# A change to a kernel

A Trainium2 kernel in Tile for eight cores. Each change is traced through the code before it is run; then its result is given, and at the end why.

## The inputs

From the reference program:

~~~python
kernel_name = 'mk_seq_postln_d1_jaxref_r4_9c2f24'
_drawn_inputs = setup_float32
def setup_float32(seed: int=0):
    np.random.seed(seed)
    _w = jnp.asarray
    def _L0_attn_setup():
        import jax, jax.numpy as jnp
        import numpy as np
        D_MODEL = 256
        NUM_HEADS = 16
        BATCH = 2
        SEQ = 512
        def _trunc_normal(key, shape, std):
            return jax.random.truncated_normal(key, -3.0, 3.0, shape, dtype=jnp.float32) * std
        key = jax.random.key(0)
        kx, kq, kk, kv, ko = jax.random.split(key, 5)
        std = (2.0 / (D_MODEL + D_MODEL)) ** 0.5
        return {'X': jax.random.normal(kx, (BATCH, SEQ, D_MODEL), dtype=jnp.float32), 'q_proj': _trunc_normal(kq, (D_MODEL, D_MODEL), std), 'k_proj': _trunc_normal(kk, (D_MODEL, D_MODEL), std), 'v_proj': _trunc_normal(kv, (D_MODEL, D_MODEL), std), 'o_proj': _trunc_normal(ko, (D_MODEL, D_MODEL), std)}
    _L0_attn_in = _L0_attn_setup()
    def _L0_ffn_setup():
        import jax, jax.numpy as jnp
        import numpy as np
        NUM_HEADS = 16
        TOP_K = 2
        key = jax.random.key(0)
        ks = jax.random.split(key, 5)
        B, S, D, E = (4, 512, 256, 8)
        scale = 0.02
        return {'x': jax.random.normal(ks[0], (B, S, D), dtype=jnp.float32), 'W_qkv': jax.random.normal(ks[1], (D, 3 * D), dtype=jnp.float32) * scale, 'b_qkv': jnp.zeros((3 * D,), dtype=jnp.float32), 'W_gate': jax.random.normal(ks[2], (D, E), dtype=jnp.float32) * scale, 'b_gate': jnp.zeros((E,), dtype=jnp.float32), 'W_experts': jax.random.normal(ks[3], (E, D, D), dtype=jnp.float32) * scale, 'b_experts': jnp.zeros((E, D), dtype=jnp.float32)}
    _L0_ffn_in = _L0_ffn_setup()
    _d = {'L0_attn_X': _L0_attn_in['X'], 'L0_attn_q_proj': _L0_attn_in['q_proj'], 'L0_attn_k_proj': _L0_attn_in['k_proj'], 'L0_attn_v_proj': _L0_attn_in['v_proj'], 'L0_attn_o_proj': _L0_attn_in['o_proj'], 'L0_ffn_W_qkv': _L0_ffn_in['W_qkv'], 'L0_ffn_b_qkv': _L0_ffn_in['b_qkv'], 'L0_ffn_W_gate': _L0_ffn_in['W_gate'], 'L0_ffn_b_gate': _L0_ffn_in['b_gate'], 'L0_ffn_W_experts': _L0_ffn_in['W_experts'], 'L0_ffn_b_experts': _L0_ffn_in['b_experts']}
    _x0 = _d['L0_attn_X']
    _d['L0_attn_X'] = jax.random.normal(jax.random.fold_in(jax.random.key(0), 1), (4, 2048, 256), dtype=_x0.dtype)
    del _x0
    return _d
def setup_float32(seed=0):
    import zlib
    import numpy as np
    out = dict(_drawn_inputs(seed))
    spreads = {'L0_ffn_b_qkv': (0.0, 0.1), 'L0_ffn_b_gate': (0.0, 0.1), 'L0_ffn_b_experts': (0.0, 0.33)}
    factors = {'L0_ffn_W_qkv': 4.558}
    for name, (base, spread) in spreads.items():
        noise = np.random.default_rng([zlib.crc32(name.encode()), seed]).standard_normal(out[name].shape)
        drawn = base * np.exp(spread * noise) if base else spread * noise
        out[name] = jnp.asarray(drawn.astype(out[name].dtype))
    for name, factor in factors.items():
        out[name] = (out[name] * factor).astype(out[name].dtype)
    return out
def setup_inputs():
    return {k: jnp.asarray(v).astype(jnp.bfloat16) for k, v in setup_float32(0).items()}
~~~

## The kernel

This version passes the check below.

~~~python
import numpy as np
import concourse.bass as bass
from concourse import mybir
from concourse.kernels.custom_comms.subchip_allgather import tile_subchip_allgather
BF = mybir.dt.bfloat16
F32 = mybir.dt.float32
U32 = mybir.dt.uint32
AF = mybir.ActivationFunctionType
ALU = mybir.AluOpType
AX = mybir.AxisListType
PSUM = bass.MemoryType.PSUM
NPBF = mybir.dt.np(BF)
BIG = 30000.0
EPS = 1e-5
SCALE = 0.25
ONES2 = 0x3F803F80
LAG = 2
SLOT = 1815
def input_shard_spec():
    return {"L0_attn_X": (("core_a", "core_b"), None, None)}
class Lane:
    def __init__(self):
        self.q, self.hold = [], 0
    def add(self, cols, dve, name, fn):
        self.q.append((cols, dve, name, fn))
class Stream:
    def __init__(self, nc, ps, pp, lanes, done):
        self.nc, self.ps, self.pp, self.lanes, self.done = nc, ps, pp, lanes, done
        self.slot, self.pend, self.free, self.credit = 0, [], 0.0, 0.0
    def step(self, lane, at):
        cols, dve, name, fn = lane.q.pop(0)
        fn()
        self.done.add(name)
        pe = cols * 0.833 + (107 if cols else 0)
        self.credit -= pe
        self.free = max(self.free, at) + pe + dve + 250
    def need(self, name):
        if name is None or name in self.done:
            return
        lane = next(l for l in self.lanes if any(x[2] == name for x in l.q))
        while name not in self.done:
            self.step(lane, self.slot * SLOT)
    def bg(self, off):
        at = self.slot * SLOT + off
        if self.free > at + 150 or self.credit < 250:
            return
        for lane in self.lanes:
            if lane.q and lane.hold <= self.slot:
                self.step(lane, at)
                return
    def run(self, u):
        nc = self.nc
        for n in u["need"]:
            self.need(n)
        s = [self.ps.tile([128, 1024], F32, name="s", tag="s") for _ in range(2)]
        p = self.pp.tile([128, 2048], BF, name="p", tag="p")
        u["qk"](s)
        w = u["width"]
        for i in range(2):
            if w == 512:
                nc.scalar.activation(p[:, i * 1024:(i + 1) * 1024], s[i][:], AF.Exp, scale=SCALE)
            else:
                nc.scalar.activation(p[:, i * 1024:(i + 1) * 1024].rearrange("p (b c) -> p b c", b=2)[:, :, 0:w],
                                     s[i][:].rearrange("p (b c) -> p b c", b=2)[:, :, 0:w], AF.Exp, scale=SCALE)
        u["mask"](p)
        self.credit = min(max(self.credit, -300) + 740, 900)
        self.free = min(self.free, self.slot * SLOT + 600)
        self.pend.append((self.slot, u, p))
        self.bg(540)
        self.pv(self.slot - LAG)
        self.bg(1500)
        self.slot += 1
    def pv(self, upto, force=False):
        closed = False
        while self.pend and self.pend[0][0] <= upto:
            _, u, p = self.pend[0]
            if u["first"] and closed and not force:
                break
            self.pend.pop(0)
            for n in u["vneed"]:
                self.need(n)
            u["pv"](p)
            if u["done"]:
                u["done"]()
                closed = True
    def finish(self):
        while self.pend:
            self.pv(self.slot, True)
def kernel(tc, ins, outs):
    nc = tc.nc
    X = ins["L0_attn_X"]
    out = outs[0]
    ident = np.eye(128)
    ak = np.zeros((8, 128))
    kind = np.zeros((8, 1024))
    qind = np.zeros((2, 8, 1024))
    for j in range(8):
        for h in range(4):
            ak[j, 32 * h + 16 + j] = 1.0
        kind[j, j * 128:(j + 1) * 128] = 1.0
        qind[0, j, j * 128:(j + 1) * 128] = -BIG
    c_id = nc.inline_tensor(ident.astype(NPBF), name="c_id")
    kaug_d = np.zeros((128, 1024))
    qaug_d = np.zeros((2, 128, 1024))
    for h in range(4):
        kaug_d[32 * h + 16:32 * h + 24] = kind
        qaug_d[:, 32 * h + 16:32 * h + 24] = qind
    c_kaug = nc.inline_tensor(kaug_d.astype(NPBF), name="c_kaug")
    c_qaug = nc.inline_tensor(qaug_d.astype(NPBF), name="c_qaug")
    c_aug = nc.inline_tensor(np.concatenate([ak, kind[:, 0:512]], 1).astype(NPBF), name="c_aug")
    c_qind = nc.inline_tensor(qind.astype(NPBF), name="c_qind")
    c_iota = nc.inline_tensor(np.tile(np.arange(8.0), (128, 1)).astype(np.float32), name="c_iota")
    ag_in = [nc.dram_tensor(f"ag_in{i}", [512, 256], BF) for i in range(2)]
    ag_out = [nc.dram_tensor(f"ag_out{i}", [2, 512, 256], BF) for i in range(2)]
    urgent, prep, chain, fill = Lane(), Lane(), Lane(), Lane()
    done = set()
    with (
        tc.tile_pool(name="c", bufs=1) as cp,
        tc.tile_pool(name="p", bufs=LAG + 2) as pp,
        tc.tile_pool(name="w", bufs=2) as wp,
        tc.tile_pool(name="s", bufs=3, space=PSUM) as ps,
        tc.tile_pool(name="a", bufs=1, space=PSUM) as pa,
        tc.tile_pool(name="m", bufs=1, space=PSUM) as pm,
        tc.manual_schedule(),
    ):
        stream = Stream(nc, ps, pp, [urgent, prep, chain, fill], done)
        def const(shape, dt, name, tag=None):
            return cp.tile(shape, dt, name=name, tag=tag or name)
        def bank(dt=F32, n=512, name="m"):
            return pm.tile([128, n], dt, name=name, tag="m")
        idb = const([128, 128], BF, "idb")
        xs = [const([128, 8, 256], BF, f"xs{t}") for t in range(2)]
        xv = X[0].rearrange("(j t p) d -> t p j d", t=2, p=128)
        wq = const([128, 2, 256], BF, "wq")
        wk = const([128, 2, 256], BF, "wk")
        wv = const([128, 2, 256], BF, "wv")
        wo = const([128, 2, 256], BF, "wo")
        def wload(eng, t, name):
            eng.dma_start(out=t[:], in_=ins[name].rearrange("(r p) d -> p r d", p=128))
        nc.sync.dma_start(out=idb[:], in_=c_id[:])
        wload(nc.scalar, wk, "L0_attn_k_proj")
        wload(nc.scalar, wq, "L0_attn_q_proj")
        pid = nc.sync.partition_id()
        half = nc.sync.snap(pid % 2)
        who = [half, 1 - half]
        def xload(t, j0):
            nc.sync.dma_start(
                out=xs[t][:, j0:j0 + 4, :],
                in_=xv[bass.ds(who[t], 1), :, j0:j0 + 4, :].rearrange("o p j d -> p (o j) d"))
        xload(0, 0)
        xload(1, 0)
        aug = const([8, 640], BF, "aug")
        nc.scalar.dma_start(out=aug[:], in_=c_aug[:])
        ak_s, kind_s = aug[:, 0:128], aug[:, 128:640]
        wload(nc.scalar, wv, "L0_attn_v_proj")
        qind_s = const([8, 512], BF, "qind_s")
        nc.sync.dma_start(out=qind_s[:], in_=c_qind[bass.ds(half, 1), :, 0:512].rearrange("o j q -> j (o q)"))
        kaug = const([128, 1024], BF, "kaug")
        nc.scalar.dma_start(out=kaug[:], in_=c_kaug[:])
        qaug = const([128, 1024], BF, "qaug")
        nc.sync.dma_start(out=qaug[:], in_=c_qaug[bass.ds(half, 1)].rearrange("o r q -> r (o q)"))
        xload(0, 4)
        xload(1, 4)
        wload(nc.sync, wo, "L0_attn_o_proj")
        wqkv = const([128, 2, 768], BF, "wqkv")
        nc.sync.dma_start(out=wqkv[:], in_=ins["L0_ffn_W_qkv"].rearrange("(r p) f -> p r f", p=128))
        bqkv_r = const([1, 768], BF, "bqkv_r")
        nc.sync.dma_start(out=bqkv_r[:], in_=ins["L0_ffn_b_qkv"].rearrange("(o f) -> o f", o=1))
        bg_r = const([1, 8], BF, "bg_r")
        nc.sync.dma_start(out=bg_r[:], in_=ins["L0_ffn_b_gate"].rearrange("(o f) -> o f", o=1))
        wg = const([128, 2, 8], BF, "wg")
        nc.sync.dma_start(out=wg[:], in_=ins["L0_ffn_W_gate"].rearrange("(r p) e -> p r e", p=128))
        iota8 = const([128, 8], F32, "iota8")
        nc.sync.dma_start(out=iota8[:], in_=c_iota[:])
        be_s = const([8, 256], BF, "be_s")
        nc.sync.dma_start(out=be_s[:], in_=ins["L0_ffn_b_experts"][:])
        we = const([128, 2, 8, 256], BF, "we")
        for r in range(2):
            nc.sync.dma_start(out=we[:, r], in_=ins["L0_ffn_W_experts"].rearrange("e (r p) f -> r p e f", p=128)[r])
        wkT = const([128, 2, 16, 32], BF, "wkT")
        wqT = const([128, 2, 16, 32], BF, "wqT")
        wq2 = const([128, 2, 16, 32], BF, "wq2")
        wk2 = const([128, 2, 16, 32], BF, "wk2")
        b2r = const([1, 2, 16, 32], BF, "b2r")
        V1 = const([128, 2, 8, 16, 32], BF, "V1")
        V2 = const([128, 16, 16, 32], BF, "V2")
        ones_r = const([1, 128], BF, "ones_r")
        neghalf = const([128, 8], F32, "neghalf")
        warm = const([128, 512], BF, "warm")
        def u32(ap):
            return ap.bitcast(U32)
        nc.gpsimd.memset(u32(warm[:]), 0)
        for t in (wkT, wqT):
            nc.vector.memset(u32(t[:].rearrange("p k h c -> p (k h) c")[:, :, 16:32]), 0)
        for t in range(2):
            nc.vector.memset(u32(V1[:, t, 0:4].rearrange("p j h c -> p (j h) c")[:, :, 16:32]), ONES2)
        nc.gpsimd.memset(ones_r[:], 1.0)
        nc.gpsimd.memset(neghalf[:], -0.5)
        for t in range(2):
            nc.gpsimd.memset(u32(V1[:, t, 4:8].rearrange("p j h c -> p (j h) c")[:, :, 16:32]), ONES2)
        for t in (wq2, wk2):
            nc.gpsimd.memset(u32(t[:].rearrange("p k h c -> p (k h) c")[:, :, 16:32]), 0)
        nc.gpsimd.memset(u32(b2r[:].rearrange("p k h c -> p (k h c)")), 0)
        nc.gpsimd.memset(u32(V2[:].rearrange("p k h c -> p (k h) c")[:, :, 16:32]), ONES2)
        dummy = wp.tile([128, 8], F32, name="dummy", tag="dummy")
        nc.scalar.activation(dummy[:], warm[:, 0:8], AF.Exp)
        wps = ps.tile([128, 1024], F32, name="wps", tag="s")
        for i in range(5):
            nc.tensor.matmul(wps[:, 0:512], lhsT=warm[:, 0:128], rhs=warm[:], start=True, stop=True)
        def copy(eng, o, i):
            if eng == "v":
                nc.vector.tensor_copy(o, i)
            else:
                nc.scalar.copy(o, i)
        def wtrans(src, dst, padded, eng, s):
            for r in range(2):
                for kt in range(2):
                    nc.tensor.transpose(s[:, (kt * 2 + r) * 128:(kt * 2 + r + 1) * 128],
                                        src[:, r, kt * 128:(kt + 1) * 128], idb[:])
            if padded:
                copy(eng, dst[:].rearrange("p k h c -> p (k h) c")[:, :, 0:16],
                     s[:].rearrange("p (m c) -> p m c", c=16))
            else:
                copy(eng, dst[:].rearrange("p k c -> p (k c)"), s[:])
        wvT = const([128, 2, 256], BF, "wvT")
        woT = const([128, 2, 256], BF, "woT")
        xT = const([128, 2, 2, 1024], BF, "xT")
        KT1 = const([128, 4, 2, 1024], BF, "KT1")
        QT1 = const([128, 4, 1024], BF, "QT1")
        def start_bank(i, dt=F32):
            if i % 2:
                return bank(dt)
            return pa.tile([128, 512], dt, name="sb", tag="acc")
        def xtrans(j0, t, kt, eng, s):
            for j in range(4):
                nc.tensor.transpose(s[:, j * 128:(j + 1) * 128], xs[t][:, j0 + j, kt * 128:(kt + 1) * 128], idb[:])
            copy(eng, xT[:, kt, t, j0 * 128:(j0 + 4) * 128], s[:])
        def proj_k(h2, g, t, eng, m):
            c = slice(h2 * 512, h2 * 512 + 512)
            for kt in range(2):
                nc.tensor.matmul(m[:], lhsT=wkT[:, kt, 4 * g:4 * g + 4, :], rhs=xT[:, kt, t, c],
                                 start=(kt == 0), stop=(kt == 1 and t == 0))
            if t == 1:
                nc.tensor.matmul(m[:], lhsT=ak_s, rhs=kind_s[:, c], start=False, stop=True)
            copy(eng, KT1[:, g, t, c], m[:])
        def proj_q(h2, g, eng, m):
            c = slice(h2 * 512, h2 * 512 + 512)
            for kt in range(2):
                nc.tensor.matmul(m[:], lhsT=wqT[:, kt, 4 * g:4 * g + 4, :], rhs=xT[:, kt, 0, c],
                                 start=(kt == 0), stop=False)
            nc.tensor.matmul(m[:], lhsT=ak_s, rhs=qind_s[:, c], start=False, stop=True)
            copy(eng, QT1[:, g, c], m[:])
        def sbank(dt=F32):
            return ps.tile([128, 512], dt, name="sbk", tag="s")
        def proj_k_half(qt, g, t):
            c = slice(qt * 256, qt * 256 + 256)
            m = bank()
            for kt in range(2):
                nc.tensor.matmul(m[:, 0:256], lhsT=wkT[:, kt, 4 * g:4 * g + 4, :], rhs=xT[:, kt, t, c],
                                 start=(kt == 0), stop=(kt == 1))
            if t == 1:
                nc.vector.tensor_tensor(KT1[:, g, t, c], m[:, 0:256], kaug[:, c], ALU.add)
            else:
                nc.vector.tensor_copy(KT1[:, g, t, c], m[:, 0:256])
        def proj_q_half(qt, g):
            c = slice(qt * 256, qt * 256 + 256)
            m = bank()
            for kt in range(2):
                nc.tensor.matmul(m[:, 0:256], lhsT=wqT[:, kt, 4 * g:4 * g + 4, :], rhs=xT[:, kt, 0, c],
                                 start=(kt == 0), stop=(kt == 1))
            nc.vector.tensor_tensor(QT1[:, g, c], m[:, 0:256], qaug[:, c], ALU.add)
        def proj_v_half(t, j):
            m = bank()
            for kt in range(2):
                nc.tensor.matmul(m[:, 0:256], lhsT=xT[:, kt, t, j * 128:(j + 1) * 128], rhs=wvT[:, kt, :],
                                 start=(kt == 0), stop=(kt == 1))
            nc.vector.tensor_copy(V1[:, t, j, :, 0:16], m[:, 0:256].rearrange("p (m c) -> p m c", c=16))
        wtrans(wk, wkT, True, "v", start_bank(0, BF))
        wtrans(wq, wqT, True, "a", start_bank(1, BF))
        xtrans(0, 0, 0, "v", sbank(BF))
        xtrans(0, 0, 1, "a", sbank(BF))
        xtrans(0, 1, 0, "v", start_bank(0, BF))
        xtrans(0, 1, 1, "a", start_bank(1, BF))
        proj_k(0, 0, 0, "v", sbank())
        proj_q(0, 0, "a", sbank())
        proj_k(0, 0, 1, "v", start_bank(0))
        wtrans(wv, wvT, False, "a", start_bank(1, BF))
        def b2col():
            m = bank()
            for i in range(2):
                for g in range(4):
                    nc.tensor.matmul(m[:, i * 4 + g:i * 4 + g + 1], lhsT=b2r[:, i, 4 * g:4 * g + 4, :],
                                     rhs=ones_r[:, 0:1], start=True, stop=True)
            nc.vector.tensor_copy(b2c[:], m[:, 0:8])
        def vbias():
            m = bank()
            nc.tensor.matmul(m[:, 0:256], lhsT=ones_r[:], rhs=bqkv_r[:, 512:768], start=True, stop=True)
            nc.tensor.matmul(m[:, 256:264], lhsT=ones_r[:], rhs=bg_r[:], start=True, stop=True)
            nc.vector.tensor_copy(vb[:], m[:, 0:264])
        b2c = const([128, 8], F32, "b2c")
        vb = const([128, 264], F32, "vb")
        def wprep():
            for i in range(2):
                dst = (wq2, wk2)[i]
                for kt in range(2):
                    nc.gpsimd.tensor_copy(dst[:, kt, :, 0:16],
                                          wqkv[:, kt, i * 256:i * 256 + 256].rearrange("p (h c) -> p h c", c=16))
                nc.gpsimd.tensor_copy(b2r[:, i, :, 0:16],
                                      bqkv_r[:, i * 256:i * 256 + 256].rearrange("p (h c) -> p h c", c=16))
        def prep_v(j):
            for t in range(2):
                prep.add(512, 340, f"v{t}{j}", lambda t=t: proj_v_half(t, j))
        def prep_k(qt, g):
            for t in range(2):
                prep.add(512, 340, f"k{qt}{g}{t}", lambda t=t: proj_k_half(qt, g, t))
        def prep_q(qt, g):
            prep.add(512, 340, f"q{qt}{g}", lambda: proj_q_half(qt, g))
        for j in range(4):
            prep_v(j)
        for g in range(1, 4):
            for qt in range(2):
                prep_q(qt, g)
            for qt in range(2):
                prep_k(qt, g)
        prep.add(512, 350, "woT", lambda: wtrans(wo, woT, False, "v", bank(BF)))
        for t in range(2):
            for kt in range(2):
                prep.add(512, 350, f"xt{t}{kt}", lambda t=t, kt=kt: xtrans(4, t, kt, "v", bank(BF)))
        for g in range(4):
            for qt in (2, 3):
                prep_q(qt, g)
            for qt in (2, 3):
                prep_k(qt, g)
                if g == 0:
                    prep_v(2 * qt)
                    prep_v(2 * qt + 1)
        prep.add(0, 0, "wprep", wprep)
        prep.add(100, 200, "b2c", b2col)
        prep.add(400, 350, "vb", vbias)
        def l1_phase(T, fin):
            banks = []
            for j in range(4 * T):
                banks.append([(0, j, 0)])
                banks.append([(1, j, 0)])
            b = 4 * T
            banks += [[(0, b, 0)], [(1, b, 0)],
                      [(0, b + 1, 1), (0, b + 3, 3)], [(1, b + 1, 1), (1, b + 3, 3)],
                      [(0, b + 2, 2), (1, b + 2, 2)]]
            for g in range(4):
                acc = {}
                for bi, bk in enumerate(banks):
                    stream.run(l1_pass(T, g, bk, bi == 0, bi == len(banks) - 1, acc, fin))
        def l1_pass(T, g, bk, first, last, acc, fin):
            need = [] if (T == 0 and g == 0) else [f"q{2 * T + i}{g}" for i in range(2)]
            vneed = []
            for t, j, s in bk:
                if (j // 4, g) != (0, 0):
                    need.append(f"k{j // 2}{g}{t}")
                vneed.append(f"v{t}{j}")
            pieces, c = [], 0
            for (t, j, s) in bk:
                pieces.append((t, j, s, c, 512 - 128 * s))
                c += 512 - 128 * s
            row = lambda h: slice(32 * h, 32 * h + 32)
            def qk(sc):
                for t, j, s, c, n in pieces:
                    for h in range(4):
                        c0 = (h % 2) * 512 + c
                        nc.tensor.matmul(sc[h // 2][:, c0:c0 + n], lhsT=KT1[row(h), g, t, j * 128:(j + 1) * 128],
                                         rhs=QT1[row(h), g, T * 512 + 128 * s:T * 512 + 512], start=True, stop=True)
            def mask(p):
                for t, j, s, c, n in pieces:
                    if t == 0 and j >= 4 * T:
                        for i in range(2):
                            v = p[:, 1024 * i:1024 * i + 1024].rearrange("p (b c) -> p b c", b=2)[:, :, c:c + 128]
                            nc.gpsimd.affine_select(out=v, in_=v, pattern=[[0, 2], [1, 128]], compare_op=ALU.is_ge,
                                                    fill=0.0, base=0, channel_multiplier=-1)
            def pv(p):
                if first:
                    acc["t"] = pa.tile([128, 512], F32, name="acc", tag="acc")
                for i, (t, j, s, c, n) in enumerate(pieces):
                    for h in range(4):
                        nc.tensor.matmul(acc["t"][row(h), 128 * s:512], lhsT=V1[:, t, j, 4 * g + h, :],
                                         rhs=p[:, h * 512 + c:h * 512 + c + n], start=first and i == 0,
                                         stop=last and i == len(pieces) - 1)
            return dict(qk=qk, mask=mask, pv=pv, need=need, vneed=vneed, width=c, first=first,
                        done=(lambda: fin(g, acc["t"])) if last else None)
        x1f = const([128, 8, 256], F32, "x1f")
        x1b = const([128, 8, 256], BF, "x1b")
        x1T = const([128, 2, 1024], BF, "x1T")
        KT2 = const([128, 4, 2048], BF, "KT2")
        QT2 = const([128, 4, 1024], BF, "QT2")
        on1 = const([128, 4, 16, 16], BF, "on1")
        oTn = const([128, 4, 2, 128], BF, "oTn")
        groups = [list(range(8))]
        pairs = [[0, 1], [2, 3], [4, 5], [6, 7]]
        def ln_stats(y, nq, splits):
            mv = wp.tile([128, nq, 2], F32, name="mv", tag=f"mv{nq}")
            for q in range(nq):
                nc.vector.bn_aggr(mv[:, q, :], y[:, q].rearrange("p s c -> p (s c)"))
            rs = wp.tile([128, nq, 1], F32, name="rs", tag=f"rs{nq}")
            nc.vector.tensor_scalar(rs[:], mv[:, :, 1:2], EPS, None, ALU.add)
            rr = wp.tile([128, nq, 1], F32, name="rr", tag=f"rr{nq}")
            nc.gpsimd.tensor_tensor(rr[:], rs[:], neghalf[:, 0:nq].rearrange("p (q o) -> p q o", o=1), ALU.pow)
            return mv, rr
        def normed(ob, nq, put):
            m = bank(BF)
            for q in range(nq):
                nc.tensor.transpose(m[:, q * 128:(q + 1) * 128], ob[:, q * 128:(q + 1) * 128], idb[:])
            mm = m[:, 0:nq * 128].rearrange("p (q h c) -> p q h c", h=4, c=32)
            r = wp.tile([128, 4, 4, 1], F32, name="rl", tag="rl")
            nc.vector.reciprocal(r[:, 0:nq], mm[:, :, :, 16:17])
            put(mm[:, :, :, 0:16], r)
        def l1_fin(T):
            def fin(g, t):
                ob = wp.tile([128, 512], BF, name="ob", tag="ob")
                nc.vector.tensor_copy(ob[:], t[:])
                def put(v, r):
                    nc.vector.tensor_tensor(on1[:, :, 4 * g:4 * g + 4, :], v, r[:].to_broadcast([128, 4, 4, 16]), ALU.mult)
                urgent.add(512, 600, f"on{T}{g}", lambda: normed(ob, 4, put))
                if g == 3:
                    l1_tail(T)
            return fin
        def l1_otr(q0):
            m = bank(BF)
            for q in range(2):
                for k in range(2):
                    nc.tensor.transpose(m[:, (q * 2 + k) * 128:(q * 2 + k + 1) * 128],
                                        on1[:, q0 + q, 8 * k:8 * k + 8, :].rearrange("p h c -> p (h c)"), idb[:])
            nc.vector.tensor_copy(oTn[:, q0:q0 + 2].rearrange("p q k c -> p (q k c)"), m[:])
        lnst = {}
        def l1_oproj(T, q0):
            stream.need("woT")
            m = bank()
            for q in range(2):
                for k in range(2):
                    nc.tensor.matmul(m[:, q * 256:(q + 1) * 256], lhsT=oTn[:, q0 + q, k, :], rhs=woT[:, k, :],
                                     start=(k == 0), stop=(k == 1))
            b = 4 * T + q0
            y = wp.tile([128, 2, 256], F32, name="y", tag="y")
            nc.vector.tensor_tensor(y[:], m[:].rearrange("p (q d) -> p q d", q=2), xs[0][:, b:b + 2, :], ALU.add)
            st = wp.tile([128, 2, 1, 6], F32, name="st", tag="st")
            for q in range(2):
                nc.vector.bn_stats(st[:, q, 0, :], y[:, q, :])
            lnst[T, q0] = (y,) + ln_stats(st, 2, 1)
        def l1_norm(T, q0):
            y, mv, rr = lnst[T, q0]
            b = 4 * T + q0
            for q in range(2):
                nc.vector.tensor_scalar(x1f[:, b + q, :], y[:, q, :], mv[:, q, 0:1], rr[:, q, :],
                                        ALU.subtract, ALU.mult)
            nc.gpsimd.tensor_copy(x1b[:, b:b + 2, :], x1f[:, b:b + 2, :])
            nc.sync.dma_start(out=ag_in[T][q0 * 128:(q0 + 2) * 128, :].rearrange("(a p) d -> p a d", p=128),
                              in_=x1b[:, b:b + 2, :])
        def l1_x1T(T, q0):
            b = 4 * T + q0
            m = bank(BF)
            for q in range(2):
                for k in range(2):
                    nc.tensor.transpose(m[:, (k * 2 + q) * 128:(k * 2 + q + 1) * 128],
                                        x1b[:, b + q, k * 128:(k + 1) * 128], idb[:])
            nc.vector.tensor_copy(x1T[:, :, b * 128:(b + 2) * 128], m[:].rearrange("p (k q) -> p k q", k=2))
        def q2_proj(T, g, hh):
            stream.need("vb")
            m = bank()
            c = slice(T * 512 + hh * 256, T * 512 + hh * 256 + 256)
            for kt in range(2):
                nc.tensor.matmul(m[:, 0:256], lhsT=wq2[:, kt, 4 * g:4 * g + 4, :], rhs=x1T[:, kt, c],
                                 start=(kt == 0), stop=(kt == 1))
            nc.vector.tensor_scalar(QT2[:, g, c], m[:, 0:256], b2c[:, g:g + 1], None, ALU.add)
        xg, xgT = {}, {}
        def gather(T):
            tile_subchip_allgather(tc, ag_out[T][:], ag_in[T][:], replica_groups=pairs)
            xg[T] = const([128, 8, 256], BF, f"xg{T}", "xs1")
            xgT[T] = const([128, 2, 1024], BF, f"xgT{T}", "xgT")
            for r in range(2):
                nc.sync.dma_start(out=xg[T][:, 4 * r:4 * r + 4, :],
                                  in_=ag_out[T][r].rearrange("(a p) d -> p a d", p=128))
            chain.hold = stream.slot + 10
        def g_trans(T, kt, a0):
            m = bank(BF)
            for a in range(4):
                nc.tensor.transpose(m[:, a * 128:(a + 1) * 128], xg[T][:, a0 + a, kt * 128:(kt + 1) * 128], idb[:])
            nc.vector.tensor_copy(xgT[T][:, kt, a0 * 128:(a0 + 4) * 128], m[:])
        def k2_proj(T, g, hh):
            m = bank()
            for kt in range(2):
                nc.tensor.matmul(m[:, 0:256], lhsT=wk2[:, kt, 4 * g:4 * g + 4, :],
                                 rhs=xgT[T][:, kt, hh * 256:hh * 256 + 256], start=(kt == 0), stop=(kt == 1))
            c = T * 1024 + hh * 256
            nc.vector.tensor_scalar(KT2[:, g, c:c + 256], m[:, 0:256], b2c[:, 4 + g:5 + g], None, ALU.add)
        def v2_proj(T, a):
            m = bank()
            for kt in range(2):
                nc.tensor.matmul(m[:, 0:256], lhsT=xgT[T][:, kt, a * 128:(a + 1) * 128],
                                 rhs=wqkv[:, kt, 512:768], start=(kt == 0), stop=(kt == 1))
            nc.vector.tensor_tensor(V2[:, T * 8 + a, :, 0:16], m[:, 0:256].rearrange("p (m c) -> p m c", c=16),
                                    vb[:, 0:256].rearrange("p (m c) -> p m c", c=16), ALU.add)
        def l1_tail(T):
            urgent.add(512, 350, "", lambda: l1_otr(0))
            urgent.add(512, 350, "", lambda: l1_otr(2))
            urgent.add(1024, 1500, "", lambda: l1_oproj(T, 0))
            urgent.add(1024, 1500, "", lambda: l1_oproj(T, 2))
            urgent.add(0, 500, "", lambda: l1_norm(T, 0))
            urgent.add(0, 500, "", lambda: l1_norm(T, 2))
            urgent.add(0, 0, f"gath{T}", lambda: gather(T))
            def x1ts():
                for q0 in (0, 2):
                    fill.add(512, 350, f"x1T{T}{q0}", lambda q0=q0: l1_x1T(T, q0))
                for g in range(4):
                    for hh in range(2):
                        fill.add(512, 340, f"Q2{T}{g}{hh}", lambda g=g, hh=hh: q2_proj(T, g, hh))
                moe_all(T)
                l2_prep(T)
            urgent.add(0, 0, "", x1ts)
        def l2_prep(T):
            for a0 in (0, 4):
                for kt in range(2):
                    chain.add(512, 350, "", lambda a0=a0, kt=kt: g_trans(T, kt, a0))
            for g in range(4):
                for hh in range(4):
                    chain.add(512, 340, f"K2{T}{g}{hh}", lambda g=g, hh=hh: k2_proj(T, g, hh))
                    if g == 0:
                        for a0 in (2 * hh, 2 * hh + 1):
                            chain.add(512, 340, f"V2{T}{a0}", lambda a0=a0: v2_proj(T, a0))
        cmb = const([128, 8, 8], F32, "cmb")
        macc = const([128, 8, 256], F32, "macc", "xT")
        def gate(T):
            b0 = 4 * T
            m = bank()
            for q in range(4):
                for kt in range(2):
                    nc.tensor.matmul(m[:, q * 8:q * 8 + 8], lhsT=x1T[:, kt, (b0 + q) * 128:(b0 + q + 1) * 128],
                                     rhs=wg[:, kt, :], start=(kt == 0), stop=(kt == 1))
            lg = wp.tile([128, 4, 8], F32, name="lg", tag="lg")
            for q in range(4):
                nc.vector.tensor_tensor(lg[:, q, :], m[:, q * 8:q * 8 + 8], vb[:, 256:264], ALU.add)
            mx = wp.tile([128, 4, 8], F32, name="mx", tag="mx")
            ix = wp.tile([128, 4, 8], U32, name="ix", tag="ix")
            for q in range(4):
                nc.vector.max(mx[:, q, :], lg[:, q, :])
            for q in range(4):
                nc.vector.max_index(ix[:, q, :], mx[:, q, :], lg[:, q, :])
            ixf = wp.tile([128, 4, 2], F32, name="ixf", tag="ixf")
            nc.vector.tensor_copy(ixf[:], ix[:, :, 0:2])
            sh = wp.tile([128, 4, 8], F32, name="sh", tag="sh")
            nc.vector.tensor_tensor(sh[:], lg[:], mx[:, :, 0:1].to_broadcast([128, 4, 8]), ALU.subtract)
            ex = wp.tile([128, 4, 8], F32, name="ex", tag="ex")
            fill.q.insert(0, (0, 0, "", lambda: gate2(T, sh, ex, ixf)))
        def gate2(T, sh, ex, ixf):
            nc.scalar.activation(ex[:], sh[:], AF.Exp)
            fill.q.insert(0, (0, 1500, "", lambda: gate3(T, ex, ixf)))
        def gate3(T, ex, ixf):
            b0 = 4 * T
            sm = wp.tile([128, 4, 1], F32, name="sm", tag="sm")
            nc.vector.reduce_sum(sm[:], ex[:], axis=AX.X)
            rsm = wp.tile([128, 4, 1], F32, name="rsm", tag="rsm")
            nc.vector.reciprocal(rsm[:], sm[:])
            sel = wp.tile([128, 4, 8], F32, name="sel", tag="sel")
            se2 = wp.tile([128, 4, 8], F32, name="se2", tag="se2")
            for q in range(4):
                nc.vector.tensor_scalar(sel[:, q, :], iota8[:], ixf[:, q, 0:1], None, ALU.is_equal)
                nc.vector.scalar_tensor_tensor(se2[:, q, :], iota8[:], ixf[:, q, 1:2], sel[:, q, :],
                                               ALU.is_equal, ALU.add)
            nc.vector.tensor_tensor(ex[:], ex[:], rsm[:].to_broadcast([128, 4, 8]), ALU.mult)
            nc.vector.tensor_tensor(cmb[:, b0:b0 + 4, :], ex[:], se2[:], ALU.mult)
            cb = wp.tile([128, 4, 8], BF, name="cb", tag="cb")
            nc.vector.tensor_copy(cb[:], cmb[:, b0:b0 + 4, :])
            fill.q.insert(0, (512, 350, "", lambda: gate4(T, cb)))
        def gate4(T, cb):
            m = bank(BF)
            for q in range(4):
                nc.tensor.transpose(m[0:8, q * 128:(q + 1) * 128], cb[:, q, :], idb[:])
            cT = wp.tile([8, 512], BF, name="cT", tag="cT")
            nc.vector.tensor_copy(cT[:], m[0:8, :])
            fill.q.insert(0, (600, 600, "", lambda: gate5(T, cT, 0)))
            fill.q.insert(1, (600, 600, "", lambda: gate5(T, cT, 2)))
        def gate5(T, cT, q0):
            m = bank()
            for q in range(2):
                nc.tensor.matmul(m[:, q * 256:(q + 1) * 256], lhsT=cT[:, (q0 + q) * 128:(q0 + q + 1) * 128],
                                 rhs=be_s[:], start=True, stop=True)
            b = 4 * T + q0
            nc.vector.tensor_tensor(macc[:, b:b + 2, :], m[:].rearrange("p (q d) -> p q d", q=2),
                                    x1f[:, b:b + 2, :], ALU.add)
        def moe(b, e):
            m = bank()
            for kt in range(2):
                nc.tensor.matmul(m[:, 0:256], lhsT=x1T[:, kt, b * 128:(b + 1) * 128], rhs=we[:, kt, e, :],
                                 start=(kt == 0), stop=(kt == 1))
            nc.vector.scalar_tensor_tensor(macc[:, b, :], m[:, 0:256], cmb[:, b, e:e + 1], macc[:, b, :],
                                           ALU.mult, ALU.add)
        def moe_all(T):
            fill.add(200, 1500, f"gate{T}", lambda: gate(T))
            for q in range(4):
                for e in range(8):
                    fill.add(512, 400, f"moe{T}{q}{e}", lambda q=q, e=e: moe(4 * T + q, e))
        def l2_pass(q0, nq, g, kbs, first, last, acc, fin):
            need = [f"Q2{q0 // 512}{g}{h}" for h in range(q0 % 512 // 256, (q0 % 512 + nq + 255) // 256)]
            need += [f"K2{kb // 8}{g}{kb % 8 // 2}" for kb in kbs]
            vneed = [f"V2{kb // 8}{kb % 8}" for kb in kbs]
            row = lambda h: slice(32 * h, 32 * h + 32)
            def qk(sc):
                for i, kb in enumerate(kbs):
                    for h in range(4):
                        c0 = (h % 2) * 512 + i * nq
                        nc.tensor.matmul(sc[h // 2][:, c0:c0 + nq], lhsT=KT2[row(h), g, kb * 128:(kb + 1) * 128],
                                         rhs=QT2[row(h), g, q0:q0 + nq], start=True, stop=True)
            def pv(p):
                if first:
                    acc["t"] = pa.tile([128, 512], F32, name="acc2", tag="acc")
                for i, kb in enumerate(kbs):
                    for h in range(4):
                        c0 = h * 512 + i * nq
                        nc.tensor.matmul(acc["t"][row(h), 0:nq], lhsT=V2[:, kb, 4 * g + h, :], rhs=p[:, c0:c0 + nq],
                                         start=first and i == 0, stop=last and i == len(kbs) - 1)
            return dict(qk=qk, mask=lambda p: None, pv=pv, need=need, vneed=vneed, width=nq * len(kbs), first=first,
                        done=(lambda: fin(g, acc["t"])) if last else None)
        def l2_phase(q0, nq, kbs, fin):
            pack = 512 // nq
            for g in range(4):
                acc = {}
                for i in range(0, len(kbs), pack):
                    stream.run(l2_pass(q0, nq, g, kbs[i:i + pack], i == 0, i + pack >= len(kbs), acc, fin))
        oP = const([128, 2, 4, 512], F32, "oP", "KT1")
        def keep(T):
            def fin(g, t):
                nc.vector.tensor_copy(oP[:, T, g], t[:])
            return fin
        def l2_fin(q0, nq, tail=False):
            nb = nq // 128
            b = q0 // 128
            y = const([128, nb, 256], F32, f"y{q0}", f"y2_{nb}")
            st = const([128, nb, 4, 6], F32, f"st{q0}", f"st2_{nb}")
            mine = const([128, nb, 256], BF, f"mine{q0}", f"mine_{nb}")
            def fin(g, t):
                ob = wp.tile([128, 512], BF, name="ob", tag="ob")
                c0 = q0 % 512
                nc.vector.tensor_tensor(ob[:, 0:nq], t[:, 0:nq], oP[:, q0 // 512, g, c0:c0 + nq], ALU.add)
                def put(v, r):
                    c = slice(64 * g, 64 * g + 64)
                    nc.vector.tensor_tensor(y[:, :, c].rearrange("p q (h c) -> p q h c", c=16), v,
                                            r[:, 0:nb].to_broadcast([128, nb, 4, 16]), ALU.mult)
                    if tail:
                        nc.vector.tensor_tensor(y[:, :, c], y[:, :, c], macc[:, b:b + nb, c], ALU.add)
                        for q in range(nb):
                            nc.vector.bn_stats(st[:, q, g, :], y[:, q, c])
                if tail and g == 3:
                    normed(ob, nb, put)
                    norm()
                    final()
                    return
                urgent.add(512, 700, "", lambda: normed(ob, nb, put))
                if g == 3:
                    for q in range(nb):
                        fill.add(0, 900, "", lambda q=q: late(q))
                    fill.add(0, 1500, "", norm)
                    fill.add(0, 0, "", final)
            def late(q):
                nc.vector.tensor_tensor(y[:, q, :], y[:, q, :], macc[:, b + q, :], ALU.add)
                for g in range(4):
                    nc.vector.bn_stats(st[:, q, g, :], y[:, q, 64 * g:64 * g + 64])
            def norm():
                mv, rr = ln_stats(st, nb, 4)
                for q in range(nb):
                    nc.vector.tensor_scalar(mine[:, q, :], y[:, q, :], mv[:, q, 0:1], rr[:, q, :],
                                            ALU.subtract, ALU.mult)
            def final():
                n = nb * 256
                ev = const([128, 8, n], BF, f"every{q0}", "V1" if nq == 512 else "QT1" if not tail else "ev")
                with tc.collective(replica_groups=groups, shared_outs=[ev[:]], sems=1) as cc:
                    inc = cc.remote_dma_broadcast_einops(ev[:], mine[:].rearrange("p q d -> p (q d)"),
                                                         remote_sem=cc.sems[0], repeat="R p f -> S p R f")
                    cc.wait_inc(cc.sems[0], inc, acquire=[ev[:]])
                for bb in range(4):
                    for t in range(2):
                        eng = (nc.sync, nc.scalar)[t] if tail else nc.sync
                        eng.dma_start(
                            out=out[bb].rearrange("(j t p) d -> t p j d", t=2, p=128)[t, :, b:b + nb, :],
                            in_=ev[:, 2 * bb + t, :].rearrange("p (j d) -> p j d", j=nb))
            return fin
        l1_phase(0, l1_fin(0))
        l1_phase(1, l1_fin(1))
        l2_phase(0, 512, list(range(0, 8)), keep(0))
        l2_phase(512, 512, list(range(0, 8)), keep(1))
        l2_phase(0, 512, list(range(8, 16)), l2_fin(0, 512))
        l2_phase(512, 256, list(range(8, 16)), l2_fin(512, 256))
        l2_phase(768, 256, list(range(8, 16)), l2_fin(768, 256, True))
        stream.finish()
~~~

## The check

Each version is built for the chip and then run in the instruction-level simulator with its race detector on. The run must end, and the outputs must be finite and agree with the reference within bounds. A version can fail by a data race, a semaphore race, a deadlock, NaN or inf, wrong values, a read of memory that it has not written, or a refusal by the build. The simulator fills memory that was never written with NaN and refuses most reads of bytes that still belong to an earlier tile. Tile gives a tile its slot at its first write; tiles of one tag take their slots in the order in which the code first writes them, while other ready work may be reordered; a deadlock over slots is found when the kernel is built. The race detector takes semaphore waits and drains, with what follows from them, as order. Queue order serves between TensorE's matmuls and transposes, except in the row-tile case below; on another engine it does not order a compute instruction's write after an earlier compute instruction's read, whatever the distance. It also counts as data races, when nothing orders them, two engines on one PSUM bank and 32-partition quadrant, reads included; two matmuls from different row tiles of one tiling mode into one bank and quadrant; and two Pool instructions in which different Q7 cores both read or both write the same 16 partitions, the cores being counted from each operand's start partition. A wait on an engine's compute instruction covers its earlier compute instructions. Most reads of SBUF or PSUM bytes last written under another tensor's name are refused, padding included.

## Change 1, to the kernel above

~~~diff
--- before.py
+++ after.py
@@ -49,6 +49,7 @@
                 self.step(lane, at)
                 return
     def run(self, u):
+        if self.slot % 10 == 0: print("SLOT", self.slot, [len(l.q) for l in self.lanes])
         nc = self.nc
         for n in u["need"]:
             self.need(n)
@@ -84,6 +85,10 @@
                 u["done"]()
                 closed = True
     def finish(self):
+        print("LEFT", [(len(l.q), l.q[:1]) for l in self.lanes])
+        for l in self.lanes:
+            while l.q:
+                self.step(l, self.slot * SLOT)
         while self.pend:
             self.pv(self.slot, True)
 def kernel(tc, ins, outs):
@@ -112,7 +117,7 @@
     c_iota = nc.inline_tensor(np.tile(np.arange(8.0), (128, 1)).astype(np.float32), name="c_iota")
     ag_in = [nc.dram_tensor(f"ag_in{i}", [512, 256], BF) for i in range(2)]
     ag_out = [nc.dram_tensor(f"ag_out{i}", [2, 512, 256], BF) for i in range(2)]
-    urgent, prep, chain, fill = Lane(), Lane(), Lane(), Lane()
+    urgent, prep, own, chain, fill = Lane(), Lane(), Lane(), Lane(), Lane()
     done = set()
     with (
         tc.tile_pool(name="c", bufs=1) as cp,
@@ -123,7 +128,7 @@
         tc.tile_pool(name="m", bufs=1, space=PSUM) as pm,
         tc.manual_schedule(),
     ):
-        stream = Stream(nc, ps, pp, [urgent, prep, chain, fill], done)
+        stream = Stream(nc, ps, pp, [urgent, prep, own, chain, fill], done)
         def const(shape, dt, name, tag=None):
             return cp.tile(shape, dt, name=name, tag=tag or name)
         def bank(dt=F32, n=512, name="m"):
@@ -506,10 +511,10 @@
             urgent.add(0, 0, f"gath{T}", lambda: gather(T))
             def x1ts():
                 for q0 in (0, 2):
-                    fill.add(512, 350, f"x1T{T}{q0}", lambda q0=q0: l1_x1T(T, q0))
+                    own.add(512, 350, f"x1T{T}{q0}", lambda q0=q0: l1_x1T(T, q0))
                 for g in range(4):
                     for hh in range(2):
-                        fill.add(512, 340, f"Q2{T}{g}{hh}", lambda g=g, hh=hh: q2_proj(T, g, hh))
+                        own.add(512, 340, f"Q2{T}{g}{hh}", lambda g=g, hh=hh: q2_proj(T, g, hh))
                 moe_all(T)
                 l2_prep(T)
             urgent.add(0, 0, "", x1ts)
@@ -526,6 +531,7 @@
         cmb = const([128, 8, 8], F32, "cmb")
         macc = const([128, 8, 256], F32, "macc", "xT")
         def gate(T):
+            stream.need(f"x1T{T}2")
             b0 = 4 * T
             m = bank()
             for q in range(4):
~~~

### Trace

**Step 1. The hunks.**
- `run` prints queue lengths. No instruction is emitted.
- `finish` prints, then drains every lane before the pending `pv` calls.
- A lane `own` is created and placed between `prep` and `chain`.
- `x1ts` moves the two `x1T` and eight `Q2` items per T from `fill` to `own`. They touch x1T, QT2 and the bank of tag "m".
- `gate` calls `stream.need(f"x1T{T}2")`.

**Step 2. The gate call.** Can `need` fail to find the name? `own.add(..., f"x1T{T}{q0}", ...)` with q0=2 gives "x1T02" or "x1T12", the names asked for. `fill` is stepped by `bg` only when urgent, prep and own are empty, so the name is already in `done`. `vb` comes from `prep`, also empty by then. This call changes nothing.

**Step 3. How many items does `bg` take per slot?** At the start of each slot `free` is cut to slot+600, and credit is at least -300+740=440. So `bg(540)` always runs an item if one is available. A 512-column item costs 533 PE; with dve 340 and 250 more, free is at least 540+1123=1663, above 1500+150. So `bg(1500)` is blocked after every such item. A moe item (dve 400) blocks it too. The rate is one heavy item per slot, plus whatever `need` forces.

**Step 4. Layer 1, by slot.** Phase T=0 takes 5 passes times 4, slots 0 to 19. T=1 takes 13 times 4, slots 20 to 71. `prep` has 66 items. Slot 20 forces q20 and q30, so 33 are done, the four `xt` items among them. Slot 21 closes g=3 of T=0; the urgent items run in 22 to 28, with `gather(0)` and `x1ts` in 28. The first xg takes the slot of xs1 after its last read, the `xt` items. At slot 33 forcing brings prep to 47; it ends in slot 52, as slots 35 and 48 serve urgent items.

**Step 5. Does `own` delay `g_trans(0)` past `gather(1)`?** Both xg tiles share tag "xs1". `own` for T=0 runs from slot 52 to 62 (61 is urgent). `chain` then runs in 63 to 71: nine items, the four `g_trans` first. T=1 closes in slot 73; its urgent items take 74 to 80, with `gather(1)` in 80. `g_trans(0)` is emitted by slot 66, well before. xgT is safe by the order within `chain`.

**Step 6. Layer 2, up to the first fill work.** Slots 72 to 103 are `l2_phase(0, 512, 0..7)`, 104 to 135 the second half, 136 to 167 `l2_fin(0, 512)`, 168 to 183 `l2_fin(512, 256)`, 184 to 199 the tail phase.
- Slots 81 to 90 serve `own` for T=1, ten items. At slot 104 the needed Q21 items are therefore done.
- `chain` is held to 90. Needs force K2 items; at slot 90 it stands at 22 of 28, and it finishes the T=0 part about slot 96.
- `chain` for T=1 has 28 items, slots 97 to 124.
- `fill` is reached about slot 125.

Before the change, `Q21..` sat in `fill` behind the T=0 gate and moe items, so the need at slot 104 forced all of those through at once. The move to `own` removes that forcing; nothing now needs a name held in `fill`.

**Step 7. The amount of fill work.** Per T: gate one slot, gate2 and gate3 one slot together, gate4 one, gate5 two, moe 32: 37 slots. Both T need 74. From 125 to 185 there are 61 slots, less about four for the urgent `normed` of q0=0 and three for q0=512. About 54 remain, so roughly 20 moe items are still queued when `l2_fin(512, 256)` closes at slot 185. An error of a few slots in the count above does not remove a gap of 20.

**Step 8. What is queued behind them?** `fin` for q0=512 appends `late(0)`, `late(1)`, `norm` and `final` to `fill`. They also stand behind the four `late`, `norm` and `final` of q0=0. Of these, `late` and `norm` read the tile "y512". Which slot does it use? `y = const([128, nb, 256], F32, f"y{q0}", f"y2_{nb}")`: nb is 2 for both q0=512 and q0=768, so y512 and y768 share tag "y2_2" in a pool with bufs=1. st shares "st2_2" in the same way.

The tail phase g=0 ends at slot 187; its `pv` runs in slot 189 and adds an urgent `normed`, which runs in slot 190. Its `put` writes y768 with `nc.vector.tensor_tensor(y[:, :, c]...)`. At that moment no `late` of q0=512 has been emitted. The first write of y768 asks for the only slot of the tag, whose release depends on all accessors of y512. Those accessors, `late` and `norm` on VectorE, are emitted later, in the drain of `finish`. Under `tc.manual_schedule()` the order is as written, so VectorE stops at the y768 write in front of the reads that would free the slot. That is a cycle over slots, found at the build.

**Step 9. Does the new drain save it?** It steps everything left, but only after slot 199, ten slots after the first y768 write. It secures that every moe, `late` and `final` is emitted, and no more.

**Step 10. A second fault behind it.** With `tail`, `put` adds `macc[:, b:b + nb, c]` for b=6 in slots 190 to about 198, with g=0 to 2. The moe items for blocks 6 and 7 are the last of `fill` and mostly not yet emitted, so those columns would miss expert contributions. That would be wrong values if the build got through.

**Step 11. Other places.** macc takes the slot of xT at gate5, after prep is empty. mine_2 is written for q0=768 only in the last `fin`, after the drain. QT2 writes precede their reads by `need`. The prints are harmless.

**Step 12. Weighing.** The slot cycle on "y2_2" would be met at the build, before any value is computed; the early read of macc ranks behind it. The forecast is a deadlock reported when the kernel is built.

Verdict before the run: it deadlocks (chance of passing: 5 in 100).

### Result

The version deadlocked.

~~~text
concourse.bass_interp.DeadlockException: Deadlock detected!
Tile y768_4494 (needed by I-4672, InstTensorTensor from kernel.py::648) is waiting for a slot of tag 'y2_2' of pool 'c' (bufs=1); all of that tag's slots are held by y512_4077.
Tile m_4698 (needed by I-4699, InstMatmult from kernel.py::595) is waiting for a slot of tag 'm' (without tag= or offset=, a tile's tag is its name) of pool 'm' (bufs=1); all of that tag's slots are held by m_4667.
If the tiles on a line above must be live at the same time, raise bufs= for their tag or give some of them another tag.
Core 0, ins I-4673, InstTensorTensor from kernel.py::651 deadlocked waiting for instruction I-4672, InstTensorTensor from kernel.py::648 to complete in instruction I-4673
Core 0, ins I-4674, InstBNStats from kernel.py::653 deadlocked waiting for instruction I-4672, InstTensorTensor from kernel.py::648 to complete in instruction I-4674
Core 0, ins I-4674, InstBNStats from kernel.py::653 deadlocked waiting for instruction I-4673, InstTensorTensor from kernel.py::651 to complete in instruction I-4674
Core 0, ins I-4675, InstBNStats from kernel.py::653 deadlocked waiting for instruction I-4672, InstTensorTensor from kernel.py::648 to complete in instruction I-4675
Core 0, ins I-4675, InstBNStats from kernel.py::653 deadlocked waiting for instruction I-4673, InstTensorTensor from kernel.py::651 to complete in instruction I-4675
Core 0, ins I-4675, InstBNStats from kernel.py::653 deadlocked waiting for instruction I-4674, InstBNStats from kernel.py::653 to start in instruction I-4675
Core 0, ins I-4700, InstMatmult from kernel.py::595 deadlocked waiting for instruction I-4699, InstMatmult from kernel.py::595 to start in instruction I-4700
Core 0, ins I-4701, InstTensorScalarPtr from kernel.py::597 deadlocked waiting for instruction I-4700, InstMatmult from kernel.py::595 to complete in instruction I-4701
[cut]
~~~

## Trying a fix

Step 8 found this: y768_4494, wanted by I-4672, waits for tag 'y2_2' behind y512_4077, whose late readers follow. The line on m_4698 likely follows from it. A repair can empty `fill` before the tail's first `normed`; a separate tag alone would leave step 10's early macc reads.

~~~diff
--- before.py
+++ after.py
@@ -642,4 +642,8 @@
             def fin(g, t):
                 ob = wp.tile([128, 512], BF, name="ob", tag="ob")
+                if tail and g == 0:
+                    for lane in stream.lanes:
+                        while lane.q:
+                            stream.step(lane, stream.slot * SLOT)
                 c0 = q0 % 512
                 nc.vector.tensor_tensor(ob[:, 0:nq], t[:, 0:nq], oP[:, q0 // 512, g, c0:c0 + nq], ALU.add)
~~~

The first tail `fin` comes after the last q0=512 `fin`, so the drain emits every moe, `late`, `norm` and `final` before y768, st768 or the tail's macc reads. The lane `own` stays. The drain places two `final` collectives close together, but their buffers use tags "V1" and "QT1", long idle by then. Items that gate inserts are covered by the `while`. The remaining risk is a fault in the reordered work that the deadlock hid. Chance of passing: 88 in 100.

The patched version passed the check.

The pass confirms that emptying every lane in the first tail `fin` lets the y512 reads be emitted before the y768 write. It does not test step 10's macc fault alone, and the patched version was not run on a chip. The patch cures the fault for the check and keeps `own`. It gives up spreading the backlog over the tail slots. Separate tags for y, st and mine would be another place, with the moe items still to be forced.

## Why change 1 failed

The rule, from the check: tiles of one tag take their slots in the order of their first writes; and with bufs=1 each waits for the last use of the one before. Here the last uses of y512, in `late` and `norm`, and the first write of y768 are VectorE instructions kept in the written order, so with bufs=1 the last use has to be emitted first. The change left those uses in `fill` behind a backlog of moe items. Before the change, the `need` for Q2100 pulled `fill` forward past the T=0 moe items, which likely brought the y512 reads out in time.

On a chip. The build stops while the instructions are being ordered, so no program exists and nothing reaches a chip.

The trace in hindsight. The forecast was right, and step 8 decided it: the message names the pair of tiles found there. The counts of steps 4 and 7 hold: 66 prep items, and 74 fill slots against about 54 free ones, a gap of about 20. Step 6 is wrong on one point about the old kernel: by the same slot count `bg` had run the T=0 gate items in about slots 85 to 89, while `chain` was held, so the `need` at slot 104 still had the moe items to force but not the gate items. The forecast does not turn on it. The message's line on tag 'm' was not foreseen. Step 10's second fault, the early read of macc for blocks 6 and 7, was never reached by a run of the failing version. The patched version closes it too, since its drain emits all moe items before the first tail `normed` is queued.

To carry over. When work moves out of a lane whose names were forced by `need`, recount what stays queued there. Then check, for each bufs=1 tag shared by successive phases, that no use of the old tile stands behind the new tile's first write in the same engine's order, or waits for that write in another way.
